# A change to a kernel

A Trainium2 kernel in raw Bass. Each change is traced through the code before it is run; then its result is given, and at the end why.

## The inputs

The reference program's inputs, by name, type and shape:

~~~text
x: float32 [4096, 128]
adj: float32 [4096, 4096]
L0_gnn_h0: float32 [4096, 128]
L0_gnn_a: float32 [256, 1]
L0_gnn_temp: float32 [5]
L1_gnn_weight: float32 [128, 128]
L1_gnn_bias: float32 [128]
L2_gnn_gcn_w: float32 [128, 128]
L2_gnn_gcn_b: float32 [128]
L2_gnn_ln_g: float32 [128]
L2_gnn_ln_b: float32 [128]
L2_gnn_w_in: float32 [128, 512]
L2_gnn_conv_w: float32 [256, 4]
L2_gnn_conv_b: float32 [256]
L2_gnn_w_xp: float32 [256, 40]
L2_gnn_w_dt: float32 [8, 256]
L2_gnn_b_dt: float32 [256]
L2_gnn_A_log: float32 [256, 16]
L2_gnn_D_skip: float32 [256]
L2_gnn_w_out: float32 [256, 128]
L3_gnn_W: float32 [128, 128]
L3_gnn_B: float32 [128]
~~~

## The kernel

This version passes the check below. Parts that the changes do not touch are left out, as marked.

~~~python
from contextlib import ExitStack
import concourse.bass as bass
from concourse import mybir
ALU = mybir.AluOpType
ACT = mybir.ActivationFunctionType
AX_X = mybir.AxisListType.X
F32, BF16, F16 = mybir.dt.float32, mybir.dt.bfloat16, mybir.dt.float16
F8, U8, I32 = mybir.dt.float8e4, mybir.dt.uint8, mybir.dt.int32
RMAX = bass.bass_isa.ReduceOp.max
P = 128
N = 4096
D = 128
NT = N // P
BANK = 512
COLS = D + 3
ALPHA = 0.2
THRESH = 1e-6
EPS = 1e-5
SUMSCALE = 16384.0
HALFMAX = 30000.0
ROWNORM = 11.32
SPREAD = 14.0
DI = 256
NH = DI // P
DS = 16
DTR = 8
KC = 4
T = 1024
NCH = N // T
TB = T // BANK
TPC = T // P
class Chain:
    def __init__(self, eng, sem):
        self.eng, self.sem, self.start, self.per = eng, sem, 0, None
    def begin(self, idx=0, per=None):
        self.idx, self.k = idx, 0
        self.per = self.per if per is None else per
    def __call__(self, ins):
        self.k += 1
        ins.then_inc(self.sem, 1)
        at = self.start + self.k
        if self.per is not None:
            at = at + self.idx * self.per
        self.eng.wait_ge(self.sem, at)
    def end(self):
        if self.per is None:
            self.per = self.k
        assert self.per == self.k
    def close(self, n=1):
        self.start += n * self.per
        self.per = None
def build(nc, A, out):
    ctx = ExitStack()
    with ctx:
        ctx.enter_context(nc.allow_non_contiguous_dma(reason="a few small vectors go to one element a partition"))
        sb = lambda n, s, d: ctx.enter_context(nc.sbuf_tensor(n, s, d))
        sem = lambda n: ctx.enter_context(nc.semaphore(n))
# ... lines 58 to 96 left out
        EE = sb("EE", [P, 2, NT], F32)
# ... lines 98 to 109 left out
        sc = sb("sc", [P, 48], F32)
        stat = sb("stat", [P, 4], F32)
        red = sb("red", [P, 4], F32)
        ta = sb("ta", [P, 2, 2 * COLS], F32)
# ... lines 114 to 121 left out
        xn = sb("xn", [P, 2, D], F32)
        x3t = sb("x3t", [P, D], F32)
        flag = sb("flag", [P, 1], I32)
        W3, b3row = ones, a2rep
        outt = xn
        cwrow = s1r[:, 0, 0:2 * DI * KC].bitcast(F32)
        dbcs = mT[0:DTR + 2 * DS, 0, :].bitcast(F32)
        PS = ctx.enter_context(nc.psum_tensor("PS", [P, 8, BANK], F32))
        stS = nc.dram_tensor("scratch_s1T", [NT, P, N], U8).ap()
        stM = nc.dram_tensor("scratch_mT", [NT, P, N], U8).ap()
        f2d = nc.dram_tensor("scratch_f2", [1, N], F32).ap()
        bcd = nc.dram_tensor("scratch_bc", [2 * DS, N], F32).ap()
# ... lines 134 to 138 left out
        S = {n: sem(n) for n in (
            "pad", "s_f2d", "s_flag", "s_x", "s_w", "s_id", "s_tr0", "s_xT", "s_f", "s_fc", "s_col", "s_red", "s_ex", "s_exd", "s_y0", "s_y0a", "s_init",
            "v_chain", "a_chain", "g_chain", "p_w",
            "adj0", "adj1", "a_s1", "a_adjT", "a_adjE", "a_s1Tp", "a_s1E", "a_s2", "a_prod", "a_ta", "a_tail", "a_feat", "a_low", "a_spl", "a_stS0", "a_stS1", "a_stM0", "a_stM1",
# ... lines 143 to 146 left out
            "m_dA", "m_dBu", "m_h", "m_st", "m_hC", "m_y", "m_yg", "m_yo", "m_o", "m_var", "m_std", "m_x3", "m_out0", "m_out1", "m_s0")}
        S.update({"g_" + n: sem("g_" + n) for n in ("bar", "in", "adj", "ask", "did", "rows", "tr", "trE", "prod", "end",
                                                    "hx", "hT", "hE", "px", "pT", "pE", "py", "pd", "fin", "var", "std", "out")})
        def passed(eng):
            eng.sem_inc(S["pad"], 1)
# ... lines 152 to 160 left out
        PER = NH * DS
        def chunks(eng, chunk, c0):
            chunk(c0, 0)
            with eng.Fori(1, NCH) as a:
                chunk(a + c0 if c0 else a, a)
        def bank2(b):
            return PS[:, b:b + TB, :].rearrange("p b n -> p (b n)")
        def mamba_sync(q, c0):
            def chunk(c, a):
# ... lines 170 to 187 left out
                for t in range(TPC):
                    q.wait_ge(S["m_x3"], c * TPC + t + 1)
                    passed(q)
                    q.dma_start(out_rows[bass.ds(a * TPC + t, 1)].rearrange("o p d -> (o p) d"), outt[:, t % 2, :]).then_inc(S[f"m_out{t % 2}"], 16)
            chunks(q, chunk, c0)
        def mamba_pe(p, c0):
            p.wait_ge(S["m_s0"], 4 if c0 else 2)
            def chunk(c, a):
                p.wait_ge(S["m_o"], c * TPC)
                for h in range(NH):
                    for b in range(TB):
                        for k in range(KC):
                            ins = p.matmul(PS[:, TB * h + b, :], wtap[:, k, h * P:(h + 1) * P], h2T[:, bass.ds(a * T + (b * BANK + k), BANK)], start=(k == 0), stop=(k == KC - 1))
                    ins.then_inc(S["m_x"], 1)
                for h in range(NH):
                    for b in range(TB):
                        ins = p.matmul(PS[:, 4 + TB * h + b, :], win[:, DI + h * P:DI + (h + 1) * P], h2T[:, bass.ds(a * T + (b * BANK + KC - 1), BANK)], start=True, stop=True)
                    ins.then_inc(S["m_z"], 1)
                p.wait_ge(S["m_u"], c * NH + NH)
                for b in range(TB):
                    for h in range(NH):
                        ins = p.matmul(PS[0:DTR + 2 * DS, b, :], wxp[:, h, :], u[:, h, b * BANK:(b + 1) * BANK], start=(h == 0), stop=(h == NH - 1))
                ins.then_inc(S["m_dbc"], 1)
                p.wait_ge(S["m_dbcE"], c + 1)
                p.wait_ge(S["m_sz"], c * NH + NH)
                for h in range(NH):
                    for b in range(TB):
                        ins = p.matmul(PS[:, 4 + TB * h + b, :], wdt[:, h * P:(h + 1) * P], dbcs[0:DTR, b * BANK:(b + 1) * BANK], start=True, stop=True)
                    ins.then_inc(S["m_dt"], 1)
                for i in range(PER):
                    h = i % NH
                    p.wait_ge(S["m_hC"], c * PER + i + 1)
                    for b in range(TB):
                        ins = p.matmul(PS[:, TB * h + b, :], idf[:], hC[:, i % 2, b * BANK:(b + 1) * BANK], start=(i < NH), stop=(i >= PER - NH))
                    ins.then_inc(S["m_y"], 1)
                p.wait_ge(S["m_yg"], c * NH + NH)
                p.wait_ge(S["m_sp"], c * NH + NH)
                for t in range(TPC):
                    bank = 4 + t % 4
                    if t >= 4:
                        p.wait_ge(S["m_o"], c * TPC + t - 3)
                    for h in range(NH):
                        ins = p.matmul(PS[:, bank, 0:D], dtu[:, h, t * P:(t + 1) * P], wout[:, h, :], start=(h == 0), stop=(h == NH - 1))
                    ins.then_inc(S["m_yo"], 1)
            chunks(p, chunk, c0)
# ... lines 233 to 273 left out
            def chunk(c, a):
                g.wait_ge(S["m_dtu"], c * NH + NH)
                for i in range(PER):
                    n, h = i // NH, i % NH
                    if h == 0:
                        g.wait_ge(S[f"m_B{n % 2}"], c * (8 * DS) + 16 * (n // 2 + 1))
                    if i < 2:
                        g.wait_ge(S["m_h"], c * PER)
                    else:
                        g.wait_ge(S["m_h"], c * PER + i - 1)
                    g.tensor_tensor(dBu[:, i % 2, :], dtu[:, h, :], Br[:, n % 2, :], ALU.mult).then_inc(S["m_dBu"], 1)
            chunks(g, chunk, c0)
        def mamba_vector(v, ct, norm, c0):
            def chunk(c, a):
                ct.begin(a, 4 * NH + (7 if c0 else 6) * TPC)
                for h in range(NH):
                    v.wait_ge(S["m_sp"], c * NH + h + 1)
                    ct(v.scalar_tensor_tensor(out=dt[:, h, :], in0=sp[:, 0, :], scalar=1.0, in1=sp2[:, 0, :], op0=ALU.subtract, op1=ALU.subtract))
                    ct(v.tensor_tensor(dt[:, h, :], sp[:, 1, :], dt[:, h, :], ALU.subtract))
                    ct(v.tensor_tensor(dt[:, h, :], dt[:, h, :], sp2[:, 1, :], ALU.add))
                    v.tensor_tensor(dtu[:, h, :], dt[:, h, :], u[:, h, :], ALU.mult).then_inc(S["m_dtu"], 1)
                def readout(i):
                    n, h = i // NH, i % NH
                    if h == 0:
                        v.wait_ge(S[f"m_C{n % 2}"], c * (8 * DS) + 16 * (n // 2 + 1))
                    if i < 2:
                        v.wait_ge(S["m_y"], c * PER)
                    else:
                        v.wait_ge(S["m_y"], c * PER + i - 1)
                    v.wait_ge(S["m_h"], c * PER + i + 1)
                    v.tensor_tensor(hC[:, i % 2, :], hh[:, i % 2, :], Cr[:, n % 2, :], ALU.mult).then_inc(S["m_hC"], 1)
                    v.tensor_copy(state[:, i:i + 1], hh[:, i % 2, T - 1:T]).then_inc(S["m_st"], 1)
                for i in range(PER):
                    v.wait_ge(S["m_dA"], c * PER + i + 1)
                    v.wait_ge(S["m_dBu"], c * PER + i + 1)
                    v.wait_ge(S["m_st"], c * PER + (i - 1 if i >= 2 else 0))
                    v.tensor_tensor_scan(hh[:, i % 2, :], dA[:, i % 2, :], dBu[:, i % 2, :], state[:, i:i + 1], ALU.mult, ALU.add).then_inc(S["m_h"], 1)
                    if i:
                        readout(i - 1)
                readout(PER - 1)
                v.wait_ge(S["m_y"], c * PER + PER)
                v.wait_ge(S["m_st"], c * PER + PER)
                for h in range(NH):
                    ct(v.scalar_tensor_tensor(out=u[:, h, :], in0=u[:, h, :], scalar=dskip[:, h:h + 1], in1=bank2(TB * h), op0=ALU.mult, op1=ALU.add))
                    v.tensor_tensor(dtu[:, h, :], u[:, h, :], sz[:, h, :], ALU.mult).then_inc(S["m_yg"], 1)
                for t in range(TPC):
                    r = xs[:, bass.ds(a * TPC + t, 1), :].rearrange("p o d -> p (o d)")
                    v.wait_ge(S["m_yo"], c * TPC + t + 1)
                    ct(v.tensor_tensor(tb[:, 0:D], PS[:, 4 + t % 4, 0:D], r, ALU.add))
                    v.sem_inc(S["m_o"], 1)
                    ct(norm("m", tb[:, 0:D], x3t[:], 0, c * 2 * TPC + 2 * t + 1))
                    if c0:
                        passed(v)
                        ct(v.tensor_copy(r, x3t[:]))
                    if t >= 2:
                        v.wait_ge(S[f"m_out{t % 2}"], c * 64 + 16 * (t // 2))
                    else:
                        v.wait_ge(S[f"m_out{t % 2}"], c * 64)
                    norm("m", x3t[:], outt[:, t % 2, :], 1, c * 2 * TPC + 2 * t + 2).then_inc(S["m_x3"], 1)
                    v.wait_ge(S["m_x3"], c * TPC + t + 1)
                ct.end()
            chunks(v, chunk, c0)
            ct.close(NCH)
        A0, A1 = adjt[:, 0, :], adjt[:, 1, :]
        GT = s1r[:, :, :].rearrange("p a n -> p (a n)").bitcast(F32)
        KEYS1, KEYS2, CONV, GCN, DIST = range(5)
        ASKS = [2, 2, 1, 1, 3]
        RHS = [xs, feat, feat, feat, feat]
        STEPS = [17, 14, 7, 6, 6]
        NEG = -9000000000000000.0
        def if_general(eng, body):
            eng.wait_ge(S["s_flag"], 1)
            r = eng.value_load(flag[0:1, 0:1])
            with eng.If(r > 0):
                eng.drain().then_inc(S["g_bar"], 1)
                eng.wait_ge(S["g_bar"], 5)
                body(eng)
        def general_sync(q):
            q.dma_start(xs[:, :, :], A["x"].rearrange("(t p) d -> p t d", p=P)).then_inc(S["g_in"], 16)
            q.dma_start(f2row[:, 0:N], f2d[0].partition_broadcast(P)).then_inc(S["g_in"], 16)
            q.dma_start(W3[:], A["L3_gnn_W"]).then_inc(S["g_in"], 16)
            q.dma_start(b3row[:], A["L3_gnn_B"].partition_broadcast(P)).then_inc(S["g_in"], 16)
            for m in range(5):
                if m == DIST:
                    mamba_sync(q, NCH)
                    for par in range(2):
                        q.wait_ge(S[f"m_out{par}"], 16 * NT)
                with q.Fori(0, NT) as it:
                    q.wait_ge(S["g_end"], it + (1 + m * NT))
                    passed(q)
                    if m == KEYS2:
                        q.dma_start(h0t[:, 0, :], h0_rows[bass.ds(it, 1)].rearrange("o p d -> (o p) d")).then_inc(S["g_adj"], 16)
                    q.dma_start(A0, adj_rows[bass.ds(it, 1)].rearrange("o p n -> (o p) n")).then_inc(S["g_adj"], 16)
                    if m == DIST:
                        q.wait_ge(S["g_fin"], it + 2)
                        passed(q)
                        q.dma_start(out_rows[bass.ds(it, 1)].rearrange("o p d -> (o p) d"), outt[:, 0, :]).then_inc(S["g_out"], 16)
            q.wait_ge(S["g_out"], 16 * NT)
        def general_pe(p):
            def product(m):
                with p.Fori(0, NT) as it:
                    p.wait_ge(S["g_rows"], it + (1 + m * NT))
                    for g in range(8):
                        if g >= 2:
                            p.wait_ge(S["g_trE"], it * 8 + (8 * m * NT + g - 1))
                        for k in range(4):
                            j = 4 * g + k
                            src = A0 if m in (CONV, GCN) else A1
                            ins = p.transpose(PS[:, 4 + g % 2, k * P:(k + 1) * P], src[:, j * P:(j + 1) * P], idf[:])
                        ins.then_inc(S["g_tr"], 1)
                    p.wait_ge(S["g_trE"], it * 8 + (8 * m * NT + 8))
                    for j in range(NT):
                        ins = p.matmul(PS[:, 0, 0:D], GT[:, j * P:(j + 1) * P], RHS[m][:, j, :], start=(j == 0), stop=(j == NT - 1))
                    ins.then_inc(S["g_prod"], 1)
                    if m == GCN:
                        p.wait_ge(S["g_hx"], it + 1)
                        p.transpose(PS[:, 6, 0:P], xn[:, 0, :], idf[:]).then_inc(S["g_hT"], 1)
            def project(k, W):
                with p.Fori(0, NT) as t:
                    p.wait_ge(S["g_px"], t + (1 + k * NT))
                    p.transpose(PS[:, 4, 0:P], xn[:, 0, :], idf[:]).then_inc(S["g_pT"], 1)
                    p.wait_ge(S["g_pE"], t + (1 + k * NT))
                    p.matmul(PS[:, 5, 0:D], xTt[:, 0, :], W[:], start=True, stop=True).then_inc(S["g_py"], 1)
            product(KEYS1)
            product(KEYS2)
            project(0, W1)
            product(CONV)
            project(1, Wg)
            product(GCN)
            mamba_pe(p, NCH)
            project(2, W3)
            product(DIST)
        def general_scalar(s, ch):
            def product(m):
                with s.Fori(0, NT) as it:
                    asks = [sum(ASKS[:m]) * NT]
                    def asked():
                        asks[0] += 1
                        s.wait_ge(S["g_ask"], it * ASKS[m] + asks[0])
                    if m in (KEYS1, KEYS2):
                        asked()
                        s.activation(A1, A1, ACT.Exp, bias=tc[:, 1:2], accum_out=tc[:, 2:3]).then_inc(S["g_did"], 1)
                    if m == KEYS1:
                        asked()
                        s.activation(A0, A1, ACT.Square, accum_out=tc[:, 3:4]).then_inc(S["g_did"], 1)
                    if m == DIST:
                        asked()
                        s.activation(A1, A1, ACT.Square, bias=tc[:, 1:2]).then_inc(S["g_did"], 1)
                        asked()
                        s.activation(A1, A1, ACT.Exp, scale=-2.0).then_inc(S["g_did"], 1)
                    for g in range(8):
                        s.wait_ge(S["g_tr"], it * 8 + (8 * m * NT + g + 1))
                        s.activation(GT[:, g * BANK:(g + 1) * BANK], PS[:, 4 + g % 2, :], ACT.Copy).then_inc(S["g_trE"], 1)
                    if m != KEYS1:
                        asked()
                        s.activation(rstd[:, 0:1], mv[:, 1:2], ACT.Sqrt, bias=sc[:, 12:13]).then_inc(S["g_did"], 1)
                    if m == GCN:
                        s.wait_ge(S["g_hT"], it + 1)
                        s.activation(h2T[:, bass.ds(it * P + 3, P)], PS[:, 6, 0:P], ACT.Identity, scale=lng[:, 0:1], bias=lnb[:, 0:1]).then_inc(S["g_hE"], 1)
            def project(k):
                with s.Fori(0, NT) as t:
                    s.wait_ge(S["g_pT"], t + (1 + k * NT))
                    s.activation(xTt[:, 0, :], PS[:, 4, 0:P], ACT.Copy).then_inc(S["g_pE"], 1)
            product(KEYS1)
            product(KEYS2)
            s.wait_ge(S["g_fin"], 1)
            s.activation(dsc[:], dinv[:], ACT.Sqrt).then_inc(S["g_std"], 1)
            project(0)
            product(CONV)
            project(1)
            product(GCN)
            mamba_scalar(s, ch, NCH)
            project(2)
            product(DIST)
        def general_gpsimd(g):
            mamba_gpsimd(g, NCH)
        def general_vector(v, ct, norm):
            row = lambda ap, t: ap[:, bass.ds(t, 1), :].rearrange("p o d -> p (o d)")
            z = tb[:, 0:D]
            def product(m):
                asks = [0]
                with v.Fori(0, NT) as it:
                    one = lambda ap: ap[:, bass.ds(it, 1)]
                    base = sum(ASKS[:m]) * NT
                    ct.begin(it, STEPS[m])
                    def ask(ins):
                        asks[0] += 1
                        ins.then_inc(S["g_ask"], 1)
                        v.wait_ge(S["g_did"], it * ASKS[m] + (base + asks[0]))
                    loads = 2 if m == KEYS2 else 1
                    v.wait_ge(S["g_adj"], it * (16 * loads) + 16 * (loads + (m + (m > KEYS2)) * NT))
                    if m in (KEYS1, KEYS2):
                        if m == KEYS1:
                            ct(v.tensor_reduce(tc[:, 4:5], A0, AX_X, ALU.add))
                            passed(v)
                            ct(v.tensor_copy(one(deg), tc[:, 4:5]))
                        ct(v.tensor_scalar(A1, f2row[:, 0:N], f12[:, bass.ds(it, 1), 0], None, ALU.add))
                        ct(v.scalar_tensor_tensor(out=A1, in0=A1, scalar=ALPHA, in1=A1, op0=ALU.mult, op1=ALU.max))
                        ct(v.tensor_scalar(A0, A0, 0.0, NEG, ALU.is_le, ALU.mult))
                        ct(v.tensor_tensor(A1, A1, A0, ALU.add))
                        ct(v.tensor_reduce(tc[:, 0:1], A1, AX_X, ALU.max))
                        ask(v.tensor_scalar(tc[:, 1:2], tc[:, 0:1], -1.0, None, ALU.mult))
                        if m == KEYS1:
                            ask(v.tensor_copy(tc[:, 0:1], tc[:, 2:3]))
                        v.sem_inc(S["g_rows"], 1)
                    elif m == DIST:
                        ct(v.memset(tc[:, 1:2], -1.0))
                        ask(v.reciprocal(A1, A0))
                        ask(v.tensor_copy(tc[:, 0:1], tc[:, 1:2]))
                        ct(v.scalar_tensor_tensor(out=A1, in0=A0, scalar=1.0, in1=A1, op0=ALU.is_lt, op1=ALU.mult))
                        v.sem_inc(S["g_rows"], 1)
                    else:
                        ct(v.memset(tc[:, 1:2], -1.0))
                        v.sem_inc(S["g_rows"], 1)
                    v.wait_ge(S["g_prod"], it + (1 + m * NT))
                    num = PS[:, 0, 0:D]
                    if m == KEYS1:
                        ct(v.reciprocal(tc[:, 4:5], tc[:, 2:3]))
                        passed(v)
                        ct(v.tensor_copy(one(rden), tc[:, 4:5]))
                        ct(v.tensor_scalar(tc[:, 5:6], tc[:, 3:4], tc[:, 4:5], 0.5, ALU.mult, ALU.mult))
                        ct(v.tensor_scalar(tc[:, 5:6], tc[:, 5:6], tc[:, 4:5], None, ALU.mult))
                        passed(v)
                        ct(v.tensor_copy(one(rsum), tc[:, 5:6]))
                        ct(v.tensor_tensor(tc[:, 6:7], sc[:, 22:23], tc[:, 5:6], ALU.subtract))
                        ct(v.tensor_scalar(z, row(xs, it), tc[:, 6:7], None, ALU.mult))
                        ct(v.scalar_tensor_tensor(out=z, in0=num, scalar=tc[:, 4:5], in1=z, op0=ALU.mult, op1=ALU.add))
                        ct(v.tensor_scalar(tb[:, D:2 * D], z, -THRESH, THRESH, ALU.max, ALU.min))
                        ct(v.tensor_tensor(row(feat, it), z, tb[:, D:2 * D], ALU.subtract))
                    elif m == KEYS2:
                        ct(v.reciprocal(tc[:, 4:5], tc[:, 2:3]))
                        ct(v.tensor_scalar(z, num, tc[:, 4:5], None, ALU.mult))
                        ct(v.scalar_tensor_tensor(out=tb[:, D:2 * D], in0=z, scalar=sc[:, 27:28], in1=row(feat, it), op0=ALU.mult, op1=ALU.add))
                        ct(v.scalar_tensor_tensor(out=z, in0=z, scalar=coe[:, 1:2], in1=row(xs, it), op0=ALU.mult, op1=ALU.add))
                        ct(v.scalar_tensor_tensor(out=z, in0=tb[:, D:2 * D], scalar=one(k2), in1=z, op0=ALU.mult, op1=ALU.add))
                        ct(v.scalar_tensor_tensor(out=z, in0=h0t[:, 0, :], scalar=sc[:, 26:27], in1=z, op0=ALU.mult, op1=ALU.add))
                    elif m == CONV:
                        ct(v.tensor_tensor(z, num, row(feat, it), ALU.add))
                        ct(v.scalar_tensor_tensor(out=z, in0=z, scalar=one(dinv), in1=row(xs, it), op0=ALU.mult, op1=ALU.add))
                        ct(v.tensor_tensor(z, z, b1row[:], ALU.add))
                    elif m == GCN:
                        ct(v.tensor_tensor(z, num, bgrow[:], ALU.add))
                        ct(v.tensor_scalar(z, z, 0.0, None, ALU.max))
                    else:
                        ct(v.tensor_tensor(z, num, row(xs, it), ALU.add))
                    if m != KEYS1:
                        ct(v.bn_stats(bn6[:], z))
                        passed(v)
                        ask(v.bn_aggr(mv[:], bn6[:]))
                        ct(v.reciprocal(rstd[:, 0:1], rstd[:, 0:1]))
                        dst = xn[:, 0, :] if m in (GCN, DIST) else row(xs, it)
                        ct(v.tensor_scalar(dst, z, mv[:, 0:1], rstd[:, 0:1], ALU.subtract, ALU.mult))
                    if m == GCN:
                        v.sem_inc(S["g_hx"], 1)
                        v.wait_ge(S["g_hE"], it + 1)
                    if m == DIST:
                        v.sem_inc(S["g_fin"], 1)
                        v.wait_ge(S["g_out"], it * 16 + 16)
                    passed(v)
                    v.sem_inc(S["g_end"], 1)
                    ct.end()
                ct.close(NT)
            def project(k, scale, bias):
                with v.Fori(0, NT) as t:
                    ct.begin(t, 2)
                    passed(v)
                    ct(v.tensor_copy(xn[:, 0, :], row(xs, t)))
                    v.sem_inc(S["g_px"], 1)
                    v.wait_ge(S["g_py"], t + (1 + k * NT))
                    if scale is not None:
                        ct(v.tensor_scalar(row(feat, t), PS[:, 5, 0:D], scale[:, bass.ds(t, 1)], None, ALU.mult))
                    elif bias is not None:
                        ct(v.tensor_tensor(row(feat, t), PS[:, 5, 0:D], bias, ALU.add))
                    else:
                        passed(v)
                        ct(v.tensor_copy(row(feat, t), PS[:, 5, 0:D]))
                    ct.end()
                ct.close(NT)
            v.wait_ge(S["g_in"], 64)
            v.sem_inc(S["g_end"], 1)
            product(KEYS1)
            ct.begin()
            ct(v.tensor_scalar(k2[:], rsum[:], coe[:, 1:2], sc[:, 25:26], ALU.mult, ALU.add))
            ct.end(); ct.close()
            product(KEYS2)
            ct.begin()
            v.tensor_scalar(dinv[:], deg[:], 1.0, None, ALU.add).then_inc(S["g_fin"], 1)
            v.wait_ge(S["g_std"], 1)
            ct(v.reciprocal(dinv[:], dsc[:]))
            ct.end(); ct.close()
            project(0, dinv, None)
            product(CONV)
            project(1, None, None)
            v.memset(h2T[:, 0:3], 0.0).then_inc(S["m_s0"], 1)
            v.memset(state[:], 0.0).then_inc(S["m_s0"], 1)
            product(GCN)
            mamba_vector(v, ct, norm, NCH)
            project(2, None, b3row[:])
            product(DIST)
        block = ctx.enter_context(nc.Block())
        def tiles(eng, step, n=NT, lag=0):
            head = 4 if lag else 2
            for it in range(head):
                step(it, it % 2, it)
            with eng.Fori(head // 2, n // 2) as i:
                step(i * 2, 0, None)
                step(i * 2 + 1, 1, None)
            for it in range(n, n + lag):
                step(it, it % 2, it)
        @block.sync
        def _(q):
            q.dma_start(xs[:, :, :], A["x"].rearrange("(t p) d -> p t d", p=P)).then_inc(S["s_x"], 16)
            q.dma_start(acol[:], A["L0_gnn_a"].rearrange("(k d) o -> d (k o)", k=2)).then_inc(S["s_x"], 16)
            q.dma_start(adjt[:, 0, :], adj_rows[0]).then_inc(S["adj0"], 16)
            q.dma_start(adjt[:, 1, :], adj_rows[1]).then_inc(S["adj1"], 16)
            n_w = 0
            for dst, src in (
                (coe[:], A["L0_gnn_temp"].partition_broadcast(P)),
                (W1[:], A["L1_gnn_weight"]), (Wg[:], A["L2_gnn_gcn_w"]),
                (b1row[:], A["L1_gnn_bias"].partition_broadcast(P)),
                (bgrow[:], A["L2_gnn_gcn_b"].partition_broadcast(P)),
                (lng[:], A["L2_gnn_ln_g"].rearrange("(p o) -> p o", o=1)),
                (lnb[:], A["L2_gnn_ln_b"].rearrange("(p o) -> p o", o=1)),
                (win[:], A["L2_gnn_w_in"]),
                (cwrow, A["L2_gnn_conv_w"].rearrange("e k -> (e k)").partition_broadcast(P)),
                (convb[:], A["L2_gnn_conv_b"].rearrange("(h p) -> p h", p=P)),
                (wxp[:], A["L2_gnn_w_xp"].rearrange("(h p) n -> p h n", p=P)),
                (wdt[:], A["L2_gnn_w_dt"]),
                (bdt[:], A["L2_gnn_b_dt"].rearrange("(h p) -> p h", p=P)),
                (Aneg[:], A["L2_gnn_A_log"].rearrange("(h p) n -> p h n", p=P)),
                (dskip[:], A["L2_gnn_D_skip"].rearrange("(h p) -> p h", p=P)),
                (wout[:], A["L2_gnn_w_out"].rearrange("(h p) n -> p h n", p=P)),
            ):
                q.dma_start(dst, src).then_inc(S["s_w"], 16)
                n_w += 1
            q.wait_ge(S["s_fc"], 8)
            q.dma_start(f2d, f2row[0:1, 0:N]).then_inc(S["s_f2d"], 16)
            def step(it, par, static):
                q.wait_ge(S["a_s1E"], 4 * (it + 1))
                passed(q)
                q.dma_start(stS[bass.ds(it, 1)].rearrange("o p n -> (o p) n"), s1T[:, par, :].bitcast(U8)).then_inc(S[f"a_stS{par}"], 16)
                q.dma_start(stM[bass.ds(it, 1)].rearrange("o p n -> (o p) n"), mT[:, par, :].bitcast(U8)).then_inc(S[f"a_stM{par}"], 16)
                if static is None or static < NT - 2:
                    q.wait_ge(S["a_s1"], it + 1)
                    passed(q)
                    q.dma_start(adjt[:, par, :], adj_rows[bass.ds(it + 2, 1)].rearrange("o p n -> (o p) n")).then_inc(S[f"adj{par}"], 16)
            step(0, 0, 0)
            step(1, 1, 1)
            with q.Fori(1, NT // 2 - 1) as i:
                step(i * 2, 0, None)
                step(i * 2 + 1, 1, None)
            step(NT - 2, 0, NT - 2)
            step(NT - 1, 1, NT - 1)
            for par in range(2):
                q.wait_ge(S[f"a_stS{par}"], 16 * NT // 2)
                q.wait_ge(S[f"a_stM{par}"], 16 * NT // 2)
            def step(it, par, static):
                if static == 0:
                    q.wait_ge(S["a_prod"], NT)
                    q.wait_ge(S["a_s2"], NT)
                elif static == 1:
                    pass
                else:
# ... lines 637 to 646 left out
                def step(it, par, static):
                    if static == 0:
                        q.wait_ge(S[prev + "_prod"], NT)
                    elif static != 1:
                        q.wait_ge(S[st + "_prod"], it - 1)
                    passed(q)
                    q.dma_start(mT[:, par, :].bitcast(U8), stM[bass.ds(it, 1)].rearrange("o p n -> (o p) n")).then_inc(S[f"{st}_ldM{par}"], 16)
                tiles(q, step)
            mamba_sync(q, 0)
            for par in range(2):
                q.wait_ge(S[f"m_out{par}"], 16 * NT // 2)
            q.wait_ge(S["s_f2d"], 16)
            if_general(q, general_sync)
# ... lines 660 to 733 left out
            def project(st, W, t, par):
                p.wait_ge(S[st + "_x1" if st == "b" else st + "_x"], t + 1)
                if st == "d" and t is not None:
                    p.wait_ge(S["d_xTe"], t)
                p.transpose(PS[:, 4, 0:P], xn[:, par, :], idf[:]).then_inc(S[st + "_xTp"], 1)
                if W is not None:
                    p.wait_ge(S[st + "_xTe"], t + 1)
                    p.wait_ge(S[st + "_low"], t)
                    p.matmul(PS[:, 5, 0:D], xTt[:, par, :], W[:], start=True, stop=True).then_inc(S[st + "_y"], 1)
# ... lines 743 to 763 left out
        def _(g):
# ... lines 765 to 769 left out
            g.wait_ge(S["s_red"], 1)
            g.partition_all_reduce(stat[:], red[:], P, RMAX).then_inc(S["s_red"], 1)
            def step(it, par, static):
                g.wait_ge(S["a_s1E"], 4 * it + 4)
                if static is None or static >= 2:
                    g.wait_ge(S["a_prod"], it - 1)
                passed(g)
                g.tensor_tensor(s2T[:, par, :], mT[:, par, :], s1T[:, par, :], ALU.subtract, saturate=False).then_inc(S["a_s2"], 1)
            tiles(g, step)
            g.wait_ge(S["s_red"], 3)
            g.partition_all_reduce(stat[:], red[:], P, RMAX).then_inc(S["s_red"], 1)
            for st, x in (("b", "b_x1"), ("c", "c_x")):
                def step(it, par, static):
                    g.wait_ge(S[x], it + 1)
                    g.tensor_copy(xs[:, bass.ds(it, 1), :].rearrange("p o d -> p (o d)"), xn[:, par, :]).then_inc(S[st + "_cp"], 1)
# ... lines 785 to 843 left out
            def rstd_step(st, t, par):
                s.wait_ge(S[st + "_var"], t + 1)
                s.activation(rstd[:, par:par + 1], mv[:, 1:2], ACT.Sqrt, bias=sc[:, 12:13]).then_inc(S[st + "_std"], 1)
            def evac_xT(st, t, par, scale):
                s.wait_ge(S[st + "_xTp"], t + 1)
                s.activation(xTt[:, par, :], PS[:, 4, 0:P], ACT.Copy).then_inc(S[st + "_xTe"], 1)
                s.wait_ge(S[st + "_y"], t + 1)
            def step(it, par, static):
                if static is None or static < NT:
                    s.wait_ge(S["b_prod"], it + 1)
                    if static is None or static >= 2:
                        s.wait_ge(S["b_tail"], it - 1)
                    s.activation(ta[:, par, 0:2 * D], PS[:, 2 * par, 0:2 * D], ACT.Copy, scale=g1[:, bass.ds(it, 1)]).then_inc(S["b_ta"], 1)
                    rstd_step("b", it, par)
                if static is None or static >= 2:
                    t, op = it - 2, par
                    evac_xT("b", t, op, None)
                    s.activation(y1[:, bass.ds(t, 1), 0:D].rearrange("p o d -> p (o d)"), PS[:, 5, 0:D], ACT.Copy, scale=dsc[:, bass.ds(t, 1)]).then_inc(S["b_hi"], 1)
            tiles(s, step, lag=2)
            def step(it, par, static):
                if static is None or static < NT:
                    s.wait_ge(S["c_prod"], it + 1)
                    if static is None or static >= 2:
                        s.wait_ge(S["c_x"], it - 1)
                    s.activation(ta[:, par, 0:D], PS[:, par, D:2 * D], ACT.Copy).then_inc(S["c_ta"], 1)
                    rstd_step("c", it, par)
                if static is None or static >= 2:
                    t, op = it - 2, par
                    evac_xT("c", t, op, None)
                    s.activation(y2[:, bass.ds(t, 1), 0:D].rearrange("p o d -> p (o d)"), PS[:, 5, 0:D], ACT.Copy, scale=sc[:, 11:12]).then_inc(S["c_hi"], 1)
            tiles(s, step, lag=2)
            def step(it, par, static):
                if static is None or static < NT:
                    s.wait_ge(S["d_prod"], it + 1)
                    if static is None or static >= 2:
                        s.wait_ge(S["d_x"], it - 1)
                    s.activation(ta[:, par, 0:D], PS[:, par, D:2 * D], ACT.Copy, scale=sc[:, 13:14]).then_inc(S["d_ta"], 1)
                    rstd_step("d", it, par)
                if static is None or static >= 2:
                    t = it - 2
                    s.wait_ge(S["d_xTp"], t + 1)
                    s.activation(h2T[:, bass.ds(t * P + 3, P)], PS[:, 4, 0:P], ACT.Identity, scale=lng[:, 0:1], bias=lnb[:, 0:1]).then_inc(S["d_xTe"], 1)
# ... lines 886 to 889 left out
        def _(v):
# ... lines 891 to 894 left out
            v.tensor_scalar(a2rep[:], ones[:], acol[:, 1:2], None, ALU.mult).then_inc(S["s_col"], 1)
            ch(v.tensor_reduce(red[:, 2:3], xs[:, :, :].rearrange("p t d -> p (t d)"), AX_X, ALU.max))
            ch(v.tensor_reduce(red[:, 3:4], xs[:, :, :].rearrange("p t d -> p (t d)"), AX_X, ALU.min))
            ch(v.tensor_scalar(red[:, 3:4], red[:, 3:4], -1.0, None, ALU.mult))
            ch(v.tensor_tensor(red[:, 2:3], red[:, 2:3], red[:, 3:4], ALU.max))
            v.wait_ge(S["s_w"], 16 * 16)
            ch(v.tensor_tensor(wtap[:, :, :], cwrow.rearrange("p (e k) -> p k e", k=KC),
# ... lines 902 to 906 left out
            v.wait_ge(S["s_f"], 10)
            ch(v.tensor_reduce(sc[:, 6:8], PS[:, 1, 0:2 * D].rearrange("p (k d) -> p k d", k=2), AX_X, ALU.max))
            ch(v.tensor_scalar(nf1[:], f12[:, :, 0], -1.0, None, ALU.mult))
            ch(v.tensor_reduce(red[:, 0:1], f12[:, :, 1], AX_X, ALU.max))
            ch(v.tensor_reduce(red[:, 1:2], f12[:, :, 1], AX_X, ALU.min))
            v.tensor_scalar(red[:, 1:2], red[:, 1:2], -1.0, None, ALU.mult).then_inc(S["s_red"], 1)
            v.wait_ge(S["s_red"], 2)
            ch(v.tensor_scalar(sc[:, 0:1], stat[:, 0:1], -1.0, None, ALU.mult))
            ch(v.tensor_scalar(sc[:, 1:2], stat[:, 0:1], -ALPHA, None, ALU.mult))
            ch(v.tensor_tensor(sc[:, 14:15], stat[:, 0:1], stat[:, 1:2], ALU.add))
            ch(v.tensor_scalar(sc[:, 2:3], stat[:, 2:3], 1e-30, 1.0 / HALFMAX, ALU.max, ALU.mult))
            ch(v.reciprocal(sc[:, 3:4], sc[:, 2:3]))
            ch(v.tensor_scalar(sc[:, 4:5], sc[:, 2:3], SUMSCALE, None, ALU.mult))
            ch(v.tensor_scalar(sc[:, 5:6], sc[:, 2:3], SUMSCALE * 2.0, None, ALU.mult))
            ch(v.tensor_scalar(Ea[:], f12[:, :, 0], stat[:, 0:1], None, ALU.add))
            ch(v.tensor_scalar(Ea2[:], Ea[:], 1.0 - ALPHA, 0.0, ALU.mult, ALU.min))
            ch(v.tensor_scalar(Eb2[:], Ea[:], ALPHA - 1.0, 0.0, ALU.mult, ALU.min))
            v.memset(sc[:, 12:13], EPS).then_inc(S["s_ex"], 1)
            v.wait_ge(S["s_exd"], 1)
# ... lines 926 to 929 left out
            ch(v.tensor_tensor(EE2[:], EE[:], EE[:], ALU.mult))
            ch(v.tensor_scalar(sc[:, 8:10], sc[:, 8:10], 1e-30, ROWNORM / HALFMAX, ALU.max, ALU.mult))
            ch(v.reciprocal(sc[:, 10:12], sc[:, 8:10]))
            ch(v.tensor_copy(sc[:, 13:14], sc[:, 9:10]))
            ch(v.tensor_scalar(sc[:, 20:25], coe[:, 0:5], -1.0, 1.0, ALU.mult, ALU.add))
# ... lines 935 to 939 left out
                    ch(v.tensor_scalar(y[:, :, c], E[:, k, :], SUMSCALE, None, ALU.mult))
                    ch(v.scalar_tensor_tensor(out=y[:, :, COLS + c], in0=E[:, k, :], scalar=SUMSCALE, in1=y[:, :, c], op0=ALU.mult, op1=ALU.subtract))
                ch(v.memset(y[:, :, D + 2], 1.0))
                ch(v.memset(y[:, :, COLS + D + 2], 0.0))
            for t in range(NT):
                v.wait_ge(S["s_init"], t + 1)
                v.scalar_tensor_tensor(out=y1[:, t, COLS:COLS + D], in0=xs[:, t, :], scalar=Es[:, 0, t:t + 1], in1=y1[:, t, 0:D], op0=ALU.mult, op1=ALU.subtract)
                ins = v.scalar_tensor_tensor(out=y2[:, t, COLS:COLS + D], in0=xs[:, t, :], scalar=Es[:, 1, t:t + 1], in1=y2[:, t, 0:D], op0=ALU.mult, op1=ALU.subtract)
            ins.then_inc(S["s_y0"], 1)
            ch.end(); ch.close()
            ct = Chain(v, S["g_chain"])
            def row(ap, t):
                return ap[:, bass.ds(t, 1), :].rearrange("p o d -> p (o d)")
            def step(it, par, static):
                if static is None or static < NT:
                    ch.begin(it)
                    v.wait_ge(S[f"adj{par}"], (it - par) * 8 + 16)
                    if static is None or static >= 2:
                        v.wait_ge(S["a_s1Tp"], 4 * (it - 1))
                    ch(v.scalar_tensor_tensor(out=s1r[:, par, :], in0=adjt[:, par, :], scalar=0.0, in1=adjt[:, par, :],
                                              op0=ALU.is_gt, op1=ALU.not_equal, accum_out=cnt[:, bass.ds(it, 1)]))
                    v.scalar_tensor_tensor(out=s1r[:, par, :], in0=f2row[:, 0:N], scalar=nf1[:, bass.ds(it, 1)], in1=adjt[:, par, :],
                                           op0=ALU.is_gt, op1=ALU.mult).then_inc(S["a_s1"], 1)
                    ch.end()
                if static is None or static >= 2:
                    t = it - 2
                    one = lambda ap: ap[:, bass.ds(t, 1)]
                    ct.begin(t)
                    Bq = PS[:, 2 * par + 1, 0:2 * COLS]
                    v.wait_ge(S["a_ta"], it - 1)
                    taq = ta[:, par, :]
                    sq = slice(D + 1, D + 2 + COLS, COLS)
                    ct(v.scalar_tensor_tensor(out=tb[:], in0=Bq, scalar=one(Eb), in1=taq, op0=ALU.mult, op1=ALU.add))
                    ct(v.tensor_scalar(tc[:, 0:2], taq[:, sq], one(Ea), None, ALU.mult))
                    ct(v.scalar_tensor_tensor(out=tc[:, 2:4], in0=Bq[:, sq], scalar=one(Eb2), in1=tc[:, 0:2], op0=ALU.mult, op1=ALU.add))
                    ct(v.tensor_copy(tc[:, 6:7], Bq[:, D + 2:D + 3]))
                    ct(v.tensor_tensor(one(deg), PS[:, 2 * par, D + 2:D + 3], tc[:, 6:7], ALU.add))
                    ct(v.tensor_tensor(tc[:, 4:5], tc[:, 2:3], tc[:, 3:4], ALU.add))
                    v.sem_inc(S["a_tail"], 1)
                    ct(v.tensor_tensor(tc[:, 8:8 + D + 1], tb[:, 0:D + 1], tb[:, COLS:COLS + D + 1], ALU.add))
                    ct(v.reciprocal(one(rden), tc[:, 8 + D:9 + D]))
                    ct(v.tensor_scalar(tc[:, 5:6], tc[:, 4:5], one(rden), 0.5 * SUMSCALE, ALU.mult, ALU.mult))
                    ct(v.tensor_scalar(one(rsum), tc[:, 5:6], one(rden), None, ALU.mult))
                    ct(v.tensor_tensor(tc[:, 4:5], sc[:, 22:23], one(rsum), ALU.subtract))
                    ct(v.tensor_tensor(tc[:, 5:6], sc[:, 4:5], one(rden), ALU.mult))
                    ct(v.tensor_scalar(tb[:, 0:D], row(xs, t), tc[:, 4:5], None, ALU.mult))
                    ct(v.scalar_tensor_tensor(out=tb[:, 0:D], in0=tc[:, 8:8 + D], scalar=tc[:, 5:6], in1=tb[:, 0:D], op0=ALU.mult, op1=ALU.add))
                    ct(v.tensor_scalar(tb[:, D:2 * D], tb[:, 0:D], -THRESH, THRESH, ALU.max, ALU.min))
                    v.tensor_tensor(row(feat, t), tb[:, 0:D], tb[:, D:2 * D], ALU.subtract).then_inc(S["a_feat"], 1)
                    v.wait_ge(S["a_spl"], it - 1)
                    for k, y in ((0, y1b), (1, y2b)):
                        ct(v.scalar_tensor_tensor(out=y[:, bass.ds(t, 1), D:2 * D].rearrange("p o d -> p (o d)"), in0=row(feat, t), scalar=Es2[:, k, bass.ds(t, 1)],
                                                  in1=y[:, bass.ds(t, 1), 0:D].rearrange("p o d -> p (o d)"), op0=ALU.mult, op1=ALU.subtract))
                    v.sem_inc(S["a_low"], 1)
                    ct.end()
            tiles(v, step, lag=2)
            ch.close(NT); ct.close(NT)
            ct.begin()
            ct(v.tensor_reduce(red[:, 0:1], cnt[:], AX_X, ALU.add))
            ct(v.tensor_reduce(red[:, 1:2], deg[:], AX_X, ALU.min))
            ct(v.tensor_scalar(red[:, 1:2], red[:, 1:2], 0.5, None, ALU.is_lt))
            ct(v.tensor_scalar(red[:, 2:3], sc[:, 14:15], SPREAD, None, ALU.is_gt))
            v.tensor_tensor(red[:, 3:4], red[:, 1:2], red[:, 2:3], ALU.max).then_inc(S["s_red"], 1)
            v.wait_ge(S["s_red"], 4)
            ct(v.tensor_tensor(stat[:, 0:1], stat[:, 0:1], stat[:, 3:4], ALU.max))
            v.tensor_scalar(flag[:], stat[:, 0:1], 0.5, None, ALU.is_gt).then_inc(S["s_flag"], 1)
            ct(v.tensor_scalar(g1[:], rden[:], sc[:, 5:6], None, ALU.mult))
            ct(v.tensor_tensor(g2[:], g1[:], Eb[:], ALU.mult))
            ct(v.tensor_tensor(g1[:], g1[:], Ea[:], ALU.mult))
            ct(v.tensor_scalar(k2[:], rsum[:], coe[:, 1:2], sc[:, 25:26], ALU.mult, ALU.add))
            ct(v.tensor_scalar(dinv[:], deg[:], 1.0, None, ALU.add))
            v.sem_inc(S["s_ex"], 1)
            v.wait_ge(S["s_exd"], 2)
            ct(v.reciprocal(dinv[:], dsc[:]))
            ct(v.tensor_scalar(dsc[:], dinv[:], sc[:, 10:11], None, ALU.mult))
            ct(v.tensor_scalar(deg[:], dinv[:], sc[:, 8:9], None, ALU.mult))
            v.sem_inc(S["s_ex"], 1)
            ct.end(); ct.close()
            def norm(st, z, dst, par, inc):
                ct(v.bn_stats(bn6[:], z))
                passed(v)
                v.bn_aggr(mv[:], bn6[:]).then_inc(S[st + "_var"], 1)
                v.wait_ge(S[st + "_std"], inc)
                ct(v.reciprocal(rstd[:, par:par + 1], rstd[:, par:par + 1]))
                return v.tensor_scalar(dst, z, mv[:, 0:1], rstd[:, par:par + 1], ALU.subtract, ALU.mult)
            def stepB(it, par, static):
                one = lambda ap: ap[:, bass.ds(it, 1)]
                if static is None or static < NT:
                    masks(it, par, static)
                    ct.begin(it)
                    v.wait_ge(S["b_ta"], it + 1)
                    ct(v.scalar_tensor_tensor(out=tb[:, 0:2 * D], in0=PS[:, 2 * par + 1, 0:2 * D], scalar=one(g2), in1=ta[:, par, 0:2 * D], op0=ALU.mult, op1=ALU.add))
                    v.sem_inc(S["b_tail"], 1)
                    ct(v.tensor_tensor(tb[:, 0:D], tb[:, 0:D], tb[:, D:2 * D], ALU.add))
                    ct(v.scalar_tensor_tensor(out=tb[:, D:2 * D], in0=tb[:, 0:D], scalar=sc[:, 27:28], in1=row(feat, it), op0=ALU.mult, op1=ALU.add))
                    ct(v.scalar_tensor_tensor(out=tb[:, 0:D], in0=tb[:, 0:D], scalar=coe[:, 1:2], in1=row(xs, it), op0=ALU.mult, op1=ALU.add))
                    ct(v.scalar_tensor_tensor(out=tb[:, 0:D], in0=tb[:, D:2 * D], scalar=one(k2), in1=tb[:, 0:D], op0=ALU.mult, op1=ALU.add))
                    v.wait_ge(S[f"b_h{par}"], (it - par) * 8 + 16)
                    ct(v.scalar_tensor_tensor(out=tb[:, 0:D], in0=h0t[:, par, :], scalar=sc[:, 26:27], in1=tb[:, 0:D], op0=ALU.mult, op1=ALU.add))
                    if static is None or static >= 2:
                        v.wait_ge(S["b_xTp"], it - 1)
                        v.wait_ge(S["b_cp"], it - 1)
                    norm("b", tb[:, 0:D], xn[:, par, :], par, it + 1).then_inc(S["b_x1"], 1)
                    v.wait_ge(S["b_x1"], it + 1)
                    ct.end()
                if static is None or static >= 2:
                    lowpart("b", y1, feat, dsc, it - 2)
            def masks(it, par, static):
                v.wait_ge(S[f"b_ldS{par}"], (it - par) * 8 + 16)
                v.wait_ge(S[f"b_ldM{par}"], (it - par) * 8 + 16)
                if static is None or static >= 2:
                    v.wait_ge(S["b_prod"], it - 1)
                passed(v)
                v.tensor_tensor(s2T[:, par, :], mT[:, par, :], s1T[:, par, :], ALU.subtract, saturate=False).then_inc(S["b_s2"], 1)
            def lowpart(st, y, keep, scale, t):
                v.wait_ge(S[st + "_hi"], t + 1)
                sca = scale[:, bass.ds(t, 1)] if keep is not None else scale
                hi = y[:, bass.ds(t, 1), 0:D].rearrange("p o d -> p (o d)")
                low = y[:, bass.ds(t, 1), D:2 * D].rearrange("p o d -> p (o d)")
                if keep is not None:
                    v.tensor_scalar(row(keep, t), PS[:, 5, 0:D], sca, None, ALU.mult)
                v.scalar_tensor_tensor(out=low, in0=PS[:, 5, 0:D], scalar=sca, in1=hi, op0=ALU.mult, op1=ALU.subtract).then_inc(S[st + "_low"], 1)
            tiles(v, stepB, lag=2)
            ct.close(NT)
            def stepC(it, par, static):
                if static is None or static < NT:
                    ct.begin(it)
                    if static == 0:
                        v.wait_ge(S["b_cp"], NT)
                    v.wait_ge(S["c_ta"], it + 1)
                    ct(v.tensor_tensor(tb[:, 0:D], ta[:, par, 0:D], row(feat, it), ALU.add))
# ... lines 1071 to 1083 left out
            def stepD(it, par, static):
                ct.begin(it)
                v.wait_ge(S["d_ta"], it + 1)
                ct(v.scalar_tensor_tensor(out=tb[:, 0:D], in0=PS[:, par, 0:D], scalar=sc[:, 13:14], in1=ta[:, par, 0:D], op0=ALU.mult, op1=ALU.add))
                ct(v.tensor_tensor(tb[:, 0:D], tb[:, 0:D], bgrow[:], ALU.add))
                ct(v.tensor_scalar(tb[:, 0:D], tb[:, 0:D], 0.0, None, ALU.max))
                if static is None or static >= 2:
                    v.wait_ge(S["d_xTp"], it - 1)
                norm("d", tb[:, 0:D], xn[:, par, :], par, it + 1).then_inc(S["d_x"], 1)
                v.wait_ge(S["d_x"], it + 1)
                ct.end()
# ... lines 1095 to 1102 left out
_INS = ['x', 'adj', 'L0_gnn_h0', 'L0_gnn_a', 'L0_gnn_temp', 'L1_gnn_weight', 'L1_gnn_bias', 'L2_gnn_gcn_w', 'L2_gnn_gcn_b', 'L2_gnn_ln_g', 'L2_gnn_ln_b', 'L2_gnn_w_in', 'L2_gnn_conv_w', 'L2_gnn_conv_b', 'L2_gnn_w_xp', 'L2_gnn_w_dt', 'L2_gnn_b_dt', 'L2_gnn_A_log', 'L2_gnn_D_skip', 'L2_gnn_w_out', 'L3_gnn_W', 'L3_gnn_B']
_OUTS = [((4096, 128), 'float32')]
def kernel(**inputs):
# ... lines 1106 to 1111 left out
    for name in _INS:
        a = _np.ascontiguousarray(inputs[name])
        arrays[f"in_{name}_dram"] = a
        args[name] = nc.dram_tensor(f"in_{name}_dram", a.shape, _mybir.dt.from_np(a.dtype), kind="ExternalInput").ap()
    shape, dtype = _OUTS[0]
    out = nc.dram_tensor("out_0_dram", shape, _mybir.dt.from_np(_np.dtype(dtype)), kind="ExternalOutput").ap()
# ... lines 1118 to 1121 left out
~~~

## The check

Each version is built for the chip and then run in the instruction-level simulator with its race detector on. The run must end, and the outputs must be finite and agree with the reference within bounds. A version can fail by a data race, a semaphore race, a deadlock, NaN or inf, wrong values, a read of memory that it has not written, or a refusal by the build. The simulator fills memory that was never written with NaN and refuses most reads of bytes that still belong to an earlier tile. The race detector takes semaphore waits and drains, with what follows from them, as order. Queue order serves between TensorE's matmuls and transposes, except in the row-tile case below; on another engine it does not order a compute instruction's write after an earlier compute instruction's read, whatever the distance. It also counts as data races, when nothing orders them, two engines on one PSUM bank and 32-partition quadrant, reads included; two matmuls from different row tiles of one tiling mode into one bank and quadrant; and two Pool instructions in which different Q7 cores both read or both write the same 16 partitions, the cores being counted from each operand's start partition. A wait on an engine's compute instruction covers its earlier compute instructions. Most reads of SBUF or PSUM bytes last written under another tensor's name are refused, padding included.

## Change 1, to the kernel above

~~~diff
--- before.py
+++ after.py
@@ -400,6 +400,7 @@
             product(CONV)
             project(1, Wg)
             product(GCN)
+            p.wait_ge(S["g_hE"], NT)
             mamba_pe(p, NCH)
             project(2, W3)
             product(DIST)
@@ -1002,7 +1003,7 @@
             v.tensor_tensor(red[:, 3:4], red[:, 1:2], red[:, 2:3], ALU.max).then_inc(S["s_red"], 1)
             v.wait_ge(S["s_red"], 4)
             ct(v.tensor_tensor(stat[:, 0:1], stat[:, 0:1], stat[:, 3:4], ALU.max))
-            v.tensor_scalar(flag[:], stat[:, 0:1], 0.5, None, ALU.is_gt).then_inc(S["s_flag"], 1)
+            v.tensor_scalar(flag[:], stat[:, 0:1], -1.0, None, ALU.is_gt).then_inc(S["s_flag"], 1)
             ct(v.tensor_scalar(g1[:], rden[:], sc[:, 5:6], None, ALU.mult))
             ct(v.tensor_tensor(g2[:], g1[:], Eb[:], ALU.mult))
             ct(v.tensor_tensor(g1[:], g1[:], Ea[:], ALU.mult))
~~~

### Trace

1. The hunks.
   - Hunk 1, `general_pe`: a PE wait on `g_hE` for `NT` = 32, between `product(GCN)` and `mamba_pe(p, NCH)`. It concerns h2T and PSUM banks 0 to 7.
   - Hunk 2, vector: the threshold for `flag` goes from 0.5 to -1.0. The same instruction increments `s_flag`. Flag bytes and shape are unchanged.

2. Hunk 2. `stat[:, 0:1]` is the maximum of two reduced values, a count and a 0/1 comparison result. Neither is negative, so `is_gt -1.0` gives 1. In `if_general`, `with eng.If(r > 0):` is now taken on every engine. Each drains, increments `g_bar` and waits for 5. So the whole general path runs and must be traced.

3. Hunk 1. Can `g_hE` reach 32? ACT increments it once per GCN row in `s.activation(h2T[...]...).then_inc(S["g_hE"], 1)`, 32 rows in all, and needs only `g_hT`, which PE has already issued. No hang. The wait orders PE's conv matmuls after the last h2T write and PE's writes to bank 6 after ACT's read of that bank. `m_s0` reaches 4 through the two general memsets. `m_o` >= 4*8 = 32 is already met by the fast pass.

4. Do the chain counts match? KEYS1: 7 before the product and 10 after = 17. KEYS2: 5+6+3 = 14. CONV: 1+3+3 = 7. GCN: 1+2+3 = 6. DIST: 2+1+3 = 6. All equal `STEPS`. `mamba_vector` with c0 = 4: 4*NH, and per t one add, two inside each norm, the outer ct and the copy = 7. This matches `(7 if c0 else 6)`.

5. Asks: KEYS1 2, KEYS2 2, CONV 1, GCN 1, DIST 3, on both vector and ACT. `g_adj`: KEYS1 row 0 waits 16. KEYS2 row 0 waits 16*(2+32), its two loads after 32 earlier ones. CONV row 0 waits 16*(1+96). DIST row 31 waits 31*16+16*(1+160) = 16*192, equal to all loads. `g_end` starts at 1 and rises per row, so A0 is reloaded only after `g_prod`. These counts close.

6. PSUM in `product`: g = 2 waits for `g_trE` one past the row's base, so bank 4 is evacuated; g = 7 waits for 6 past it. GT is rewritten by ACT after the next row's `g_tr`, which follows the old row's matmuls on PE; matmuls complete in program order, as the Trainium skill's TensorE page states. Bank 0 is rewritten after `g_rows`, which vector sends after its chained read of `num`. Closed.

7. Buffer reuse around mamba: `outt = xn`, so `outt[:, 0, :]` and `xn[:, 0, :]` are the same bytes. In the last general chunk c = 7, t runs 0..7. `mamba_sync` stores `outt[:, t % 2, :]` and increments `m_out0` or `m_out1`. For t = 6 the vector engine waits `m_out0` >= 7*64+48, covering stores through t = 4, then writes outt half 0 and increments `m_x3`. SP then issues the t = 6 store, reading half 0.

8. At t = 7 vector waits `m_out1` >= 7*64+48, covering t = 5 on the other half. It then waits on its own `m_x3`, and the chunk ends with `ct.end()`. Does anything make vector wait for the t = 6 store? Next comes `project(2, None, b3row[:])`, whose first data write at t = 0 is `ct(v.tensor_copy(xn[:, 0, :], row(xs, t)))`. Before it stands only `passed(v)`, whose printed line is a `sem_inc` on `pad`. `m_out0` at 512 is awaited by SP alone, in `q.wait_ge(S[f"m_out{par}"], 16 * NT)`, and SP then signals vector only through `g_adj`, which vector awaits in DIST, later.

9. Could the `m_out1` wait cover the t = 6 store? It is met by parity-1 stores issued before it. The Trainium skill's DMA page says completion is not FIFO per issuing engine and that only the full count of a DMA's semaphore shows it has finished. So the DMA's read of `xn[:, 0, :]` and the vector write are unordered, a write after read.

10. Remaining places. Earlier chunk boundaries are safe: t = 0 waits `m_out0` >= c*64. Fast path to general path is safe too: SP waits both `m_out` before its drain into `g_bar`. DIST stores are awaited by `g_out`. In DIST, `v.reciprocal(A1, A0)` gives inf where an adj entry is 0, and Square and Exp(-2x) would turn it into 0; this comes after `project(2)`. `mamba_scalar` and parts of `mamba_sync` are left out and not judged; neither can put a wait into the printed vector stream.

11. Weighing. The new wait is sound and the counters hold. The unordered pair of step 8 exists on every schedule because no semaphore path joins them, and it precedes the possible inf in DIST. The forecast is a data race on xn between the last even-parity mamba store and the copy in `project(2)`.

Verdict before the run: it fails with a data race (chance of passing: 8 in 100).

### Result

The version failed with a data race.

~~~text
RaceCondition: Single-core race (core 0)
WRITE(xn) without proper synchronization with prior op READ(xn) that updates m_out0 to 512, but this WRITE only waited on m_out0 >= 496. The prior op is SDMA packets on HWDGE queue of SP (qSPDynamicHW) engines 0,1,2,3,4,5,6,7,8,9,10,11,12,13,14,15 (#765 on engine 0).
Prior Instruction I-1281 :  SP DMACopy out=[dt.float32@out_0_dram_set:R[SP_tmp_1279][[128, 128], [1, 128]], R64[SP_bcreg1_lo:SP_bcreg1_hi]] in=[dt.float32@xn_set:[[256, 128], [1, 128]], R64[SP_bcreg1_lo:SP_bcreg1_hi]] queue=qSPDynamicHW mode=Copy oob_is_err=True cce_op=AluOpType.bypass single_packet=False ant_dge_precooked=True  update:S[m_out0]+=16
Current Instruction I-11637 : DVE TensorCopy out=[dt.float32@xn_set:[[256, 128], [1, 128]]] in=[dt.float32@xs_set:R[DVE_tmp_11642][[4096, 128], [1, 128]]]  update:S[g_chain]++1
~~~

## Trying a fix

Steps 7 to 9 found this fault: the WRITE is the `xn` copy in `project(2)`, the READ the t = 6 store raising `m_out0` to 512, and 496 vector's last wait. Vector needs 512 before `project(2)`; half 1 is not rewritten.

~~~diff
--- before.py
+++ after.py
@@ -570,4 +570,5 @@
             product(GCN)
             mamba_vector(v, ct, norm, NCH)
+            v.wait_ge(S["m_out0"], 16 * NT)
             project(2, None, b3row[:])
             product(DIST)
~~~

Both passes make 16 even-parity stores each, so `m_out0` ends at 32 * 16 = 512. All these stores are issued on `m_x3` counts that vector has already sent, so the wait ends and orders every half-0 read before the copy. Chain counts are unchanged. What remains is DIST, now reached: inf from `reciprocal` becomes 0 through Exp, and its stores wait on `g_out`. Left-out buffer aliases are the main risk. Chance of passing: 79 in 100.

The patched version produced NaN or inf.

~~~text
NonfiniteError: adjt has 518734 nonfinite elements, 98.94065856933594%
~~~

### A second try, on top of the first

The first fault is gone: no race on `xn` is reported, and another fault that it hid now shows. The count and share mean 518734 of 524288 = 128 * 4096 elements, the size of one half of `adjt`, likely A1. In DIST, `ask(v.reciprocal(A1, A0))` gives inf wherever an adjacency entry is 0. Square and Exp would later make it 0, but the write itself is refused. Hunk 2 set this off by running the general path on a likely sparse adjacency. The repair here keeps zeros out of the reciprocal while their weight stays 0. Replacing only zeros by -1e-9 yields about -1e9, a square near 1e18 and exp(-2e18) = 0; nonzero entries, negative ones included, keep their values, which a lower clamp would not.

~~~diff
--- before.py
+++ after.py
@@ -340,5 +340,5 @@
         ASKS = [2, 2, 1, 1, 3]
         RHS = [xs, feat, feat, feat, feat]
-        STEPS = [17, 14, 7, 6, 6]
+        STEPS = [17, 14, 7, 6, 8]
         NEG = -9000000000000000.0
         def if_general(eng, body):
@@ -480,5 +480,7 @@
                     elif m == DIST:
                         ct(v.memset(tc[:, 1:2], -1.0))
-                        ask(v.reciprocal(A1, A0))
+                        ct(v.tensor_scalar(A1, A0, 0.0, 1.0, ALU.not_equal, ALU.subtract))
+                        ct(v.scalar_tensor_tensor(out=A1, in0=A1, scalar=1e-9, in1=A0, op0=ALU.mult, op1=ALU.add))
+                        ask(v.reciprocal(A1, A1))
                         ask(v.tensor_copy(tc[:, 0:1], tc[:, 1:2]))
                         ct(v.scalar_tensor_tensor(out=A1, in0=A0, scalar=1.0, in1=A1, op0=ALU.is_lt, op1=ALU.mult))
~~~

The first new step gives 0 for nonzero entries and -1 for zeros; the second gives A0 or -1e-9, so the reciprocal and the square stay finite. Two chained steps raise the DIST count from 6 to 8, matched in `STEPS`. A1 is rewritten only after `g_prod` of the row before, so no new race is expected. The remaining risk is the last part of DIST, not yet run, and its agreement with the reference. Chance of passing: 82 in 100.

The patched version passed the check.

The pass confirms both causes together; no run had the reciprocal guard without the wait, and the patched version was not run on a chip. For the check the patch cures both faults and keeps the change whole. It adds one vector wait and two vector steps per DIST row. That A1 and a sparse adjacency were meant was marked as likely; the pass supports it. The first try has one relation turned round: the DIST stores wait on `g_fin` and raise `g_out`, on which vector and SP wait. The second try says more than is shown in two places. The message names `adjt` but no instruction, so it does not show whether the write by the reciprocal or a later read of it was refused. The square stays finite only if no nonzero adjacency entry is smaller in size than about 5.4e-20, since nonzero entries keep their values.

## Why change 1 failed

The deciding rule is in the Trainium skill's page on DMA: a DMA's semaphore shows that it is done only at its full count. Before the change the branch `with eng.If(r > 0):` was evidently not taken, which protected these lines.

The second fault has its own rule: the check can refuse nonfinite values in an intermediate tensor even where later code would turn them into 0; here the operand of the reciprocal was kept from 0.

On a chip the store could pick up new bytes, but the torn tile, row tile 3 × 8 + 6 = 30, would not last. SP awaits both `m_out` counts, and DIST then stores all `out_rows` tiles again. By the code the inf would become 0 through Square and Exp. Neither was run.

On a chip. Only the checker objects to this; by the code and the pages no harm to the result on a chip follows (not run).

The trace in hindsight. Steps 7 to 9 decided the race and hold. One detail of step 8 is wrong: after its `m_out` waits SP signals vector not only through `g_adj` but also through `g_out`; vector awaits the counts that SP raises after those waits only in DIST, so the step's conclusion stands. The recounts of steps 4 to 6 hold for the failing version, and the patched version raises the DIST count to 8. Step 10 named the inf in DIST and its place after `project(2)`, but did not ask whether the check accepts the inf before Exp removes it; the first try's run showed that it does not. Nor did the trace ask whether the torn store survives in the output.

To carry over. When a change turns on a branch that was skipped before, check each buffer at the seam between phases: the last DMA store from it has to be ordered before the next phase's writes of those bytes, for instance by a wait for its full semaphore count, under an alias such as `outt = xn` too. Check each intermediate value there as well: an inf there can fail the check even where later code would remove it.
